# A change to a kernel

A Trainium2 kernel in raw Bass. Each change is traced through the code before it is run; then its result is given, and at the end why.

## The inputs

The reference program's inputs, by name, type and shape:

~~~text
L0_attn_x: float32 [4, 512, 256]
L0_attn_Wq_down: float32 [256, 48]
L0_attn_q_norm_w: float32 [48]
L0_attn_Wq_up: float32 [48, 2048]
L0_attn_Wq_rope: float32 [256, 1024]
L0_attn_Wkv_down: float32 [256, 64]
L0_attn_kv_norm_w: float32 [64]
L0_attn_Wk_up: float32 [64, 2048]
L0_attn_Wv_up: float32 [64, 2048]
L0_attn_Wk_rope: float32 [256, 1024]
L0_attn_Wout: float32 [2048, 256]
L0_ffn_gate_w: float32 [16, 256]
L0_ffn_W1: float32 [16, 176, 256]
L0_ffn_W2: float32 [16, 256, 176]
L0_ffn_W3: float32 [16, 176, 256]
L0_ffn_Ws1: float32 [352, 256]
L0_ffn_Ws2: float32 [256, 352]
L0_ffn_Ws3: float32 [352, 256]
L0_c: float32 [4, 256]
L0_wmod: float32 [256, 1536]
~~~

## The kernel

This version passes the check below. Parts that the changes do not touch are left out, as marked.

~~~python
from contextlib import ExitStack
import math
import numpy as np
import concourse.bass as bass
from concourse import mybir
F32 = mybir.dt.float32
F32R = mybir.dt.float32r
F16 = mybir.dt.float16
I32 = mybir.dt.int32
U32 = mybir.dt.uint32
ALU = mybir.AluOpType
ACT = mybir.ActivationFunctionType
AX_X = mybir.AxisListType.X
P = 128
NB, SEQ, D = 4, 512, 256
TB = SEQ // P
NT = NB * TB
KD = D // P
H, HD, RD = 16, 128, 64
QL, KL = 48, 64
# ... lines 21 to 24 left out
E, TOPK, EG, TOPG = 16, 4, 4, 2
# ... lines 26 to 34 left out
CYCLE = 4
# ... lines 36 to 42 left out
UNITS = H * TB
PAIRS = H // 2
AHEAD = 3
MAX_AHEAD = 2 * TB
SPARE = P - RD - QL
LATENTS = KL + QL
# ... lines 49 to 70 stand in the diff
assert AUX_N % 2 == 0
ASIDE = 1
LOGIT_ORDER = [b for b in range(NB) if b != ASIDE] + [ASIDE]
PADS = SLOT_TILES // NB
assert PADS * NB == SLOT_TILES
def program(nc, x, cT, wmod, wdn, wqup, wkup, wvup, wout, wrope, trig, eye, qnw_bc, kvw, kvw2, wgate, w13, w2,
            route, out):
    ctx = ExitStack()
    with ctx:
        def sb(name, shape, dt=F32):
            return ctx.enter_context(nc.sbuf_tensor(name, shape, dt))
        def sem(name):
            return ctx.enter_context(nc.semaphore(name))
# ... lines 84 to 101 left out
        def sb2(name, shape, dt=F32):
            return attention.enter_context(nc.sbuf_tensor(name, shape, dt))
# ... lines 104 to 116 left out
        lat_st = sb2("lat_st", [P, 2, 2, SEQ], F32R)
# ... lines 118 to 120 left out
        qk = sb2("qk", [P, RING, 2, 2, SEQ], F32R)
# ... lines 122 to 135 left out
        h_hl = sb1("h_hl", [P, 2, KD, SEQ], F32R)
# ... lines 137 to 150 left out
        h_f = sb1("h_f", [P, KD, SEQ])
        gabs, gsgn = h_f[:, 0, :], h_f[:, 1, :]
        wvup_s = sb1("wvup_s", [P, H, KL])
        kvw2_s = sb1("kvw2_s", [P, 1])
        xn = halves[:, 1, 0:2 * TB * D].rearrange("p (a t d) -> p a t d", a=2, t=TB)
        dsq = mod_o[:].rearrange("p a w n -> p (a w n)")[:, 0:2 * TB * (QL + KL)].rearrange("p (t n) -> p t n", t=2 * TB)
        def h_slot(b):
            return h_st if b == 0 else h_hl
        def ab_used(ab):
            return ab[0:KL].rearrange("p (h c) -> p h c", h=H)[:, :, 0:QL]
        def lat_slot(b):
# ... lines 162 to 169 stand in the diff
        p_hi = sb2("p_hi", [P, TB, SEQ], F16)
        p_lo = sb2("p_lo", [P, TB, SEQ], F16)
        oT = sb2("oT", [P, 2, 2, SEQ], F32R)
        y_gate = sb2("y_gate", [P, 2, 2, D])
# ... lines 174 to 234 left out
        ld_a, ld_b, ld_c, ld_d, ld_m, ld_v = (sem(n) for n in ("ld_a", "ld_b", "ld_c", "ld_d", "ld_m", "ld_v"))
        ld_x = [sem(f"ld_x{b}") for b in range(NB)]
        dve_c, pool_c = sem("dve_c"), sem("pool_c")
        c_exp, c_sil, mod_mm, mod_ev = sem("c_exp"), sem("c_sil"), sem("mod_mm"), sem("mod_ev")
        ab_mm, ab_ev = sem("ab_mm"), sem("ab_ev")
        m_mm, m_ev, g_mm, g_ev = sem("m_mm"), sem("m_ev"), sem("g_mm"), sem("g_ev")
        wr_h, wr_l, ab_h, ab_l = sem("wr_h"), sem("wr_l"), sem("ab_h"), sem("ab_l")
        zeroed = sem("zeroed")
        p_stat, p_rstd, p_xn, p_tr, p_h, p_hhi, p_hlo = (sem(n) for n in
            ("p_stat", "p_rstd", "p_xn", "p_tr", "p_h", "p_hhi", "p_hlo"))
        p_dn, p_ssq, p_rms, p_ncq, p_ctr, p_chi, p_clo, p_st, p_cst = (sem(n) for n in
            ("p_dn", "p_ssq", "p_rms", "p_ncq", "p_ctr", "p_chi", "p_clo", "p_st", "p_cst"))
        p_dnev = sem("p_dnev")
        staged_h, staged_l, p_st0 = sem("staged_h"), sem("staged_l"), sem("p_st0")
        filled = [sem("filled0"), sem("filled1")]
        s_score, s_max, s_exp, s_mm, s_sh, s_pv, s_norm, s_rinv = (sem(n) for n in
            ("s_score", "s_max", "s_exp", "s_mm", "s_sh", "s_pv", "s_norm", "s_rinv"))
        s_pl, v_h, v_l, log_set = (sem(n) for n in ("s_pl", "v_h", "v_l", "log_set"))
# ... lines 253 to 260 stand in the diff
        padded, pad_set, sent, masked, counted, listed, indexed, extended = (sem(n) for n in
            ("padded", "pad_set", "sent", "masked", "counted", "listed", "indexed", "extended"))
        z_x, z_hi, z_lo, z_h, z_sl, z_g, z_gt, z_gTc, z_y, z_zg = (sem(n) for n in
            ("z_x", "z_hi", "z_lo", "z_h", "z_sl", "z_g", "z_gt", "z_gTc", "z_y", "z_zg"))
        e_go, f_centred, f_h2p = sem("e_go"), sem("f_centred"), sem("f_h2p")
        z_now = sem("z_now")
        e_mul, e_sel, e_idx, e_yc = (sem(n) for n in ("e_mul", "e_sel", "e_idx", "e_yc"))
        ld_s = [sem(f"ld_s{j}") for j in range(CYCLE)]
        e_put = [sem(f"e_put{j}") for j in range(CYCLE)]
        ld_y = [sem(f"ld_y{j}") for j in range(PARTS_AHEAD)]
        y_half, y_sum, y_gat, y_add = sem("y_half"), sem("y_sum"), sem("y_gat"), sem("y_add")
        mb_st = [sem("mb_st0"), sem("mb_st1")]
        mb_ld = [sem("mb_ld0"), sem("mb_ld1")]
        ld_ws, ld_ws2, ld_w = sem("ld_ws"), sem("ld_ws2"), sem("ld_w")
        w_h, w_l, f_stat, f_rstd, f_h2, f_tr, f_h2T, f_lg, f_sg = (sem(n) for n in
            ("w_h", "w_l", "f_stat", "f_rstd", "f_h2", "f_tr", "f_h2T", "f_lg", "f_sg"))
        e_x, e_hi, e_lo, e_h, e_sl, e_g, e_gt, e_gTc, e_y = (sem(n) for n in
            ("e_x", "e_hi", "e_lo", "e_h", "e_sl", "e_g", "e_gt", "e_gTc", "e_y"))
        block = ctx.enter_context(nc.Block())
        def aux_count(i, k):
            return k + 1 if i is None else AUX_N * i + len(AUX_FIRST) + k + 1
        def aux_home(i, k):
            return aux_bank[(k if i is None else len(AUX_FIRST) + k) % 2]
        def read_out(i, t):
            if t[0] == "sh":
                return s_sh, head_count(i, t[1]) + 1
# ... lines 287 to 293 stand in the diff
        def head_count(i, s):
            return s if i is None else H * i + s
        def pair_count(i, r):
# ... lines 297 to 302 stand in the diff
            k = 0
            for u in range(UNITS):
                for t in AUX_AT[u]:
                    yield u, k, t
                    k += 1
        AUX_K = {t: k for u, k, t in aux_tasks()}
        def prep_batch(i, r):
            return i if r < PAIRS else (i + 1) % NB
# ... lines 311 to 322 left out
        def expert_steps(engine, step, look_up=None):
# ... lines 324 to 345 left out
        def _(sp):
# ... lines 347 to 349 left out
            for b in range(NB):
                sp.dma_start(xa[:, TB * (b + 1):TB * (b + 2), :],
                             x[SEQ * b:SEQ * (b + 1)].rearrange("(t p) d -> p t d", p=P)).then_inc(ld_x[b], 16)
# ... lines 353 to 359 left out
            def store_inputs(b):
                sp.wait_ge(p_hhi, b + 1)
                sp.wait_ge(p_hlo, b + 1)
                sp.dma_start(h_dram[b], h_slot(b)[:].bitcast(F32).rearrange("p a k t -> p (a k t)"))\
                    .then_inc(p_st0 if b == 0 else p_st, 16)
# ... lines 365 to 373 left out
            def stage_inputs(b):
                sp.dma_start(h_st[:].bitcast(F32).rearrange("p a k t -> p (a k t)"),
                             h_dram[bass.ds(b, 1)].rearrange("b p n -> (b p) n")).then_inc(staged_h, 16)
            def stage_latents(b, par):
# ... lines 378 to 403 stand in the diff
                sp.dma_start(lat_dram[b], lat_slot(b).bitcast(F32).rearrange("p a t -> p (a t)"))\
                    .then_inc(p_st0 if b == 0 else p_cst, 16)
            def store_modulations(b):
                sp.wait_ge(mb_ev, b + 1)
                sp.dma_start(mod_dram[b], mod_o[:, b % 2].rearrange("p a n -> p (a n)")).then_inc(mb_st[b % 2], 16)
            store_latents(1)
            store_latents(0)
            for b in range(2):
# ... lines 412 to 421 stand in the diff
            for q in mb_st:
# ... lines 423 to 444 stand in the diff
                    sp.wait_ge(*modulated(b - 2))
                sp.dma_start(modb[:, b % 2].rearrange("p a n -> p (a n)"), mod_dram[b]).then_inc(mb_ld[b % 2], 16)
                if b == 0:
# ... lines 448 to 485 left out
        def _(pe):
# ... lines 487 to 546 left out
            def aux(i, k, t):
                dst = aux_home(i, k)
                if i is None and k >= 2:
                    pe.wait_ge(*read_out(None, AUX_FIRST[k - 2]))
                elif i is not None and k >= 2:
                    pe.wait_ge(*read_out(i, (LAST if isinstance(i, int) else AUX_LIST)[k - 2]))
                elif i is not None:
                    kind, s = AUX_LIST[AUX_N - 2 + k]
                    pe.wait_ge(*read_out(i, (kind, s - (H if kind == "sh" else PAIRS))))
                if t[0] == "pr":
# ... lines 557 to 560 left out
                    of = slice(w * P, (w + 1) * P)
# ... lines 562 to 564 left out
                elif t[0] == "kl":
                    r = t[1]
                    if i is not None and r == PAIRS:
                        pe.wait_ge(staged_l, 16 * (i + 1))
                    g = r % PAIRS
                    par = 0 if i is None else prep_batch(i, r) % 2
# ... lines 571 to 573 left out
                elif t[0] == "sh":
                    s = t[1]
                    pe.wait_ge(s_max, (0 if i is None else UNITS * i) + TB * (s + 1))
                    for q in range(TB):
                        at = (TB * s + q) % MAXES
                        mm = pe.transpose(dst[0:1, q * P:(q + 1) * P], nmax[:, at:at + 1], ident[:])
                elif t[0] == "ot":
                    p = t[1]
                    pe.wait_ge(s_norm, H * i + 2 * p + 4)
                    for q in range(TB):
                        mm = pe.transpose(dst[:, q * P:(q + 1) * P], o_tok[:, p % 2, q, :], ident[:])
                else:
                    _, g, n = t
                    if n == 0:
                        pe.wait_ge(s_ol, pair_count(i, 2 * g + 1) + 3)
                    g2 = 2 * g % PAIRS
                    for q in range(2):
                        for pp in range(2):
                            tok = slice((2 * n + q) * P, (2 * n + q + 1) * P)
                            mm = mm3(dst[:, q * D:(q + 1) * D], oT[:, pp, 0, tok], oT[:, pp, 1, tok],
                                     mout[:, 0, g2 + pp, :],
                                     mout[:, 1, g2 + pp, :], pp == 0, pp == 1)
# ... lines 596 to 603 stand in the diff
                    pe.wait_ge(s_max, k - 1)
                pe.matmul(max_bank[q % 2][:], qk[:, s % RING, 0, 0, q * P:(q + 1) * P], qk[:, s % RING, 1, 0, :],
                          start=True, stop=True).then_inc(s_mm, 1)
# ... lines 607 to 612 stand in the diff
                elif w >= 2:
                    pe.wait_ge(s_exp, w - 1)
                tok = slice(c * P, (c + 1) * P)
                mm3(score_bank[w % 2][:], qk[:, s % RING, 1, 0, tok], qk[:, s % RING, 1, 1, tok],
                    qk[:, s % RING, 0, 0, :], qk[:, s % RING, 0, 1, :], True, True).then_inc(s_score, 1)
            def weigh_values(i, u):
                s, c = u // TB, u % TB
                pe.wait_ge(s_pl, UNITS * i + u + 1)
                if c == 0:
                    pe.wait_ge(s_norm, H * i + s + 1)
                for q in range(TB):
                    tok = slice(q * P, (q + 1) * P)
# ... lines 625 to 634 left out
            pe.wait_ge(wr_l, 1)
# ... lines 636 to 646 left out
            for q in range(4):
                if q >= 2:
                    pe.wait_ge(m_ev, q - 1)
                for pr in range(2 * q, 2 * q + 2):
                    for s in range(2):
                        mm = pe.matmul(out_bank[q % 2][s * KL:(s + 1) * KL, (pr % 2) * D:(pr % 2 + 1) * D],
                                       wvup_s[:, 2 * pr + s, :], wout_s[:, 2 * pr + s, :], start=True, stop=True)
                mm.then_inc(m_mm, 1)
# ... lines 655 to 669 stand in the diff
                    weigh_values(i, u)
                    score_max(i, u + MAX_AHEAD)
                    for t in AUX_AT[u]:
                        if t[0] == "sh":
                            aux(i, AUX_K[t], t)
                    score(i, u + AHEAD)
                    for t in AUX_AT[u]:
                        if t[0] != "sh":
                            aux(i, AUX_K[t], t)
            for k, t in enumerate(LAST):
                aux(NB, k, t)
            pe.wait_ge(s_x, PAIRS * NB + 4)
# ... lines 682 to 691 left out
            def logits(n):
# ... lines 693 to 695 left out
                for t in range(TB):
                    at = (LOGIT_ORDER[n] * TB + t) * E
# ... lines 698 to 717 left out
            def shared_position(t, par):
# ... lines 719 to 727 left out
                def turn(u, c):
                    if not within(u, NT):
                        return
                    pe.wait_ge(z_g, 2 * u + c + 1)
                    if not (static(u) and u == 0):
                        pe.wait_ge(z_gTc, 2 * u + c - 1)
                    turn_gated(c).then_inc(z_gt, 1)
# ... lines 735 to 784 left out
            def expert_position(n, j, experts):
# ... lines 786 to 799 left out
                if within(n + 2, SLOT_TILES):
                    m, par = n + 2, j % 2
# ... lines 802 to 809 left out
                if within(n + 1, SLOT_TILES):
                    m, par = n + 1, (j + 1) % 2
# ... lines 812 to 831 left out
        def _(dve):
# ... lines 833 to 868 left out
            def latents(b):
# ... lines 870 to 885 left out
            def split_latents(b):
# ... lines 887 to 889 left out
                dve.tensor_tensor(lat_slot(b)[:, 1, :], max_bank[b % 2][:], lat_slot(b)[:, 0, :].bitcast(F32),
                                  ALU.subtract).then_inc(p_clo, 1)
            statistics(0)
            dve.wait_ge(c_sil, 1)
            dve.tensor_copy(csil_bc[:].rearrange("p k b n -> p (k b) n"), csil[:].rearrange("p k b -> p (k b)")
                            .unsqueeze(2).to_broadcast([P, KD * NB, P])).then_inc(c_sil, 1)
# ... lines 896 to 919 left out
            for z in range(2):
                dve.wait_ge(ab_mm, z + 1)
                dve.scalar_tensor_tensor(
                    out=ab_f[:, z * 8 * QL:(z + 1) * 8 * QL].rearrange("p (h c) -> p h c", h=8),
                    in0=out_bank[z][0:KL, 0:8 * QL].rearrange("p (h c) -> p h c", h=8), scalar=kvw_s[:, 0:1],
                    in1=qnwb_s[:].unsqueeze(1).to_broadcast([KL, 8, QL]), op0=ALU.mult, op1=ALU.mult).then_inc(ab_ev, 1)
# ... lines 926 to 929 left out
            dve.tensor_tensor(wr_lo[:].rearrange("p k g n -> p (k g n)"), wr_raw,
                              wr_hi[:].bitcast(F32).rearrange("p k g n -> p (k g n)"), ALU.subtract).then_inc(wr_l, 1)
# ... lines 932 to 947 left out
            def value_weights():
                for q in range(4):
                    dve.wait_ge(m_mm, q + 1)
                    pair = slice(2 * q, 2 * q + 2)
                    dve.wait_ge(m_h, q + 1)
                    dve.scalar_tensor_tensor(out=mout[:, 1, pair, :], in0=out_bank[q % 2][:].rearrange("p (a n) -> p a n", a=2),
                                             scalar=kvw2_s[:, 0:1], in1=mout[:, 0, pair, :].bitcast(F32),
                                             op0=ALU.mult, op1=ALU.subtract).then_inc(m_ev, 1)
            dve.memset(o_tok[:, 1], 0.0).then_inc(s_norm, 1)
            dve.memset(vals[:, :, 0, KL:], V_UP)
            dve.memset(idle[:, 2:3], 0.0).then_inc(s_ol, 1)
            dve.memset(vals[:, :, 1, KL:], 0.0).then_inc(s_norm, 1)
# ... lines 960 to 975 stand in the diff
                    .then_inc(s_ol, 1)
            def gated(i, k, t):
                _, g, n = t
                dve.wait_ge(aux_done, aux_count(i, k))
                dve.wait_ge(s_x, op_count(i, g, n) + 1)
                dve.tensor_tensor(y_gate[:, n], aux_home(i, k)[:].rearrange("p (q n) -> p q n", q=2),
                                  gate[:, bass.ds(out_slot(i, g), 1), 0, :].to_broadcast([P, 2, D]),
                                  ALU.mult).then_inc(s_yg, 1)
            def row_max(i, k):
                q = k % TB
                dve.wait_ge(s_mm, (0 if i is None else UNITS * i) + k + 1)
                dve.tensor_reduce(nmax[:, k % MAXES:k % MAXES + 1], max_bank[q % 2][:], AX_X, ALU.max, negate=True)\
                    .then_inc(s_max, 1)
            def normalise(i, s):
                dve.wait_ge(s_pv, UNITS * i + TB * (s + 1))
                of_head = out_bank[s % 2][:, 0:TB * VW].rearrange("p (q c) -> p q c", q=TB)
                dve.reciprocal(rinv[:, s % 2, :].unsqueeze(2), of_head[:, :, KL:KL + 1]).then_inc(s_rinv, 1)
                dve.wait_ge(s_rinv, H * i + s + 1)
                hh = s % 2
                dve.tensor_tensor(o_tok[:, (s // 2) % 2, :, hh * KL:(hh + 1) * KL], of_head[:, :, 0:KL],
                                  rinv[:, s % 2, :].unsqueeze(2).to_broadcast([P, TB, KL]), ALU.mult).then_inc(s_norm, 1)
            dve.wait_ge(p_hhi, NB)
            dve.wait_ge(p_hlo, NB)
            turn(None, 0, AUX_FIRST[0])
            row_modulations(0)
            split_latents(2)
# ... lines 1002 to 1020 stand in the diff
            dve.wait_ge(v_h, 1)
            dve.scalar_tensor_tensor(out=vals[:, :, 1, 0:KL], in0=lat[:, :, 0:KL], scalar=V_UP, in1=vals[:, :, 0, 0:KL],
# ... lines 1023 to 1042 stand in the diff
                for t in range(first_b * TB, last_b * TB):
                    ins = dve.bn_stats(bst2[:, t, :], xa[:, TB + t, :])
                chain(ins)
# ... lines 1046 to 1048 left out
            dve.wait_ge(s_x, PAIRS * NB + 2)
            second_statistics(0, NB - 1)
            low_outputs(NB, 0, -1)
            gated(NB, 1, LAST[1])
            gated(NB, 2, LAST[2])
            dve.wait_ge(s_x, PAIRS * NB + 4)
# ... lines 1055 to 1061 stand in the diff
                for t in range(b * TB, (b + 1) * TB):
                    ins = dve.tensor_scalar(h2[:, t, 0:D], xa[:, TB + t, :], mv2[:, t, 0:1], rstd2[:, t:t + 1],
                                            ALU.subtract, ALU.mult)
# ... lines 1065 to 1069 left out
                chain(dve.tensor_tensor(rows, rows, modb[:, b % 2, 1:2, :].to_broadcast([P, TB, D]), ALU.mult))
                dve.tensor_tensor(rows, rows, modb[:, b % 2, 0:1, :].to_broadcast([P, TB, D]), ALU.add).then_inc(f_h2, 1)
            dve.wait_ge(w_h, 1)
            dve.tensor_tensor(w_lo[:, E:], w_raw[:, E:], w_hi[:, E:].bitcast(F32), ALU.subtract).then_inc(w_l, 1)
# ... lines 1074 to 1123 left out
            dve.tensor_tensor(h2[:, :, X_DEST:], rank, token_s.unsqueeze(2).to_broadcast([P, NT, E]), ALU.add).then_inc(extended, 1)
# ... lines 1125 to 1213 left out
            def expert_position(n, j):
                if within(n + 3, SLOT_TILES):
                    m, jm = n + 3, (j + 3) % CYCLE
                    dve.wait_ge(ld_s[jm], 16 * (over(m, CYCLE) + 1))
                    dve.tensor_tensor(chosen_by[:, jm], xs[:, jm, X_W:].rearrange("p (a e) -> p a e", a=2),
                                      owner[:, bass.ds(m, 1), :].to_broadcast([P, 2, E]), ALU.mult).then_inc(e_mul, 1)
# ... lines 1220 to 1222 left out
                    dve.tensor_tensor(x_hl[:, jm % 2, 1, :], x_bank[jm % 2][:, 0:D], x_hl[:, jm % 2, 0, :].bitcast(F32),
                                      ALU.subtract).then_inc(e_lo, 1)
                    dve.wait_ge(e_mul, m + 1)
                    dve.tensor_reduce(sel[:, jm], chosen_by[:, jm], AX_X, ALU.add).then_inc(e_sel, 1)
                if within(n + 2, SLOT_TILES):
                    m, jm, par = n + 2, (j + 2) % CYCLE, j % 2
# ... lines 1229 to 1234 left out
                    dve.scalar_tensor_tensor(out=g_s[:, par, :], in0=h_bank[par][:, FI:2 * FI], scalar=sel[:, jm, 0:1],
                                             in1=sl[:, par, :], op0=ALU.mult, op1=ALU.mult).then_inc(e_g, 1)
# ... lines 1237 to 1239 left out
                if within(n + 1, SLOT_TILES):
                    m, par = n + 1, (j + 1) % 2
# ... lines 1242 to 1244 left out
                    dve.tensor_copy(gT[:, par].rearrange("p c t -> p (c t)"), g_bank[par][0:FC, 0:2 * P]).then_inc(e_gTc, 1)
# ... lines 1246 to 1261 left out
        def _(act):
            act.wait_ge(ld_a, 48)
            act.activation(cexp[:], cT_s[:], ACT.Exp, scale=-1.0).then_inc(c_exp, 1)
            def split_latents(b):
                act.wait_ge(p_ctr, b + 1)
                if b > 1:
                    act.wait_ge(p_cst, 16 * (b - 1))
                act.activation(lat_slot(b)[:, 0], max_bank[b % 2][:], ACT.Copy).then_inc(p_chi, 1)
            for b in range(NB):
                act.wait_ge(p_h, KD * (b + 1))
                if b > 1:
                    act.wait_ge(p_st, 16 * (b - 1))
                act.activation(h_slot(b)[:, 0], h_f[:], ACT.Copy).then_inc(p_hhi, 1)
# ... lines 1275 to 1277 left out
            act.activation(wr_hi[:].rearrange("p k g n -> p (k g n)"), wr_raw, ACT.Copy).then_inc(wr_h, 1)
            act.wait_ge(ab_ev, 2)
            act.activation(ab_used(ab_hi), ab_f[:].rearrange("p (h c) -> p h c", h=H), ACT.Copy).then_inc(ab_h, 1)
            act.wait_ge(p_st, 16 * (NB - 1))
            split_latents(1)
            split_latents(2)
            split_latents(3)
# ... lines 1285 to 1298 stand in the diff
            def exponentials(i, u):
                act.wait_ge(s_score, (0 if i is None else UNITS * i) + u + 1)
                act.activation(p_hi[:, u % TB, :], score_bank[u % 2][:], ACT.Exp, bias=log_up[:, 0:1], scale=SCALE)
                if i is not None:
                    act.wait_ge(s_pl, UNITS * i + u - 1)
                elif u >= 2:
                    act.wait_ge(s_pl, u - 1)
# ... lines 1306 to 1344 stand in the diff
                act.wait_ge(f_lg, n + 1)
                act.activation(sg[:, b * TB:(b + 1) * TB, :], bank[(2, 5)[n % 2]][:, b * TB * E:(b + 1) * TB * E]
                               .rearrange("p (t e) -> p t e", t=TB), ACT.Exp, scale=-1.0).then_inc(f_sg, 1)
            for n in range(NB):
# ... lines 1349 to 1351 left out
                for k in range(KD):
                    ins = act.activation(h2T[:, n % 2, k, :], bank[(0, 3)[n % 2] + k][:], ACT.Copy)
# ... lines 1354 to 1358 left out
            act.activation(w_hi[:, E:], w_raw[:, E:], ACT.Copy).then_inc(w_h, 1)
# ... lines 1360 to 1362 left out
            def fetch(t):
                act.activation(x_now[:], h2[:, bass.ds(t, 1), 0:D].rearrange("p a n -> p (a n)"), ACT.Copy).then_inc(z_now, 1)
            fetch(0)
            def shared_position(t, par):
                if within(t + 2, NT):
# ... lines 1368 to 1370 left out
                    act.activation(x_hl[:, par, 0, :], x_bank[par][:, 0:D], ACT.Copy).then_inc(z_hi, 1)
# ... lines 1372 to 1379 left out
                if within(t, NT):
                    if static(t) and t == 0:
                        act.wait_ge(ld_w, 64)
                    act.activation(w_hi[:, bass.ds(t, 1)].rearrange("p a k n -> p (a k n)"),
                                   w_raw[:, bass.ds(t, 1)].rearrange("p a k n -> p (a k n)"), ACT.Copy).then_inc(w_h, 1)
            shared_steps(act, shared_position)
            def expert_position(n, j):
                if within(n + 3, SLOT_TILES):
                    m, par = n + 3, (j + 3) % 2
# ... lines 1389 to 1393 left out
                    act.activation(x_hl[:, par, 0, :], x_bank[par][:, 0:D], ACT.Copy).then_inc(e_hi, 1)
                if within(n + 2, SLOT_TILES):
                    m, par = n + 2, j % 2
# ... lines 1397 to 1401 left out
                    act.activation(sl[:, par, :], h_bank[par][:, 0:FI], ACT.Silu).then_inc(e_sl, 1)
                if within(n, SLOT_TILES):
# ... lines 1404 to 1406 left out
                    act.activation(ys[:, j], y_bank[j % 2][:, 0:D], ACT.Copy).then_inc(e_yc, 1)
            expert_steps(act, expert_position)
        @block.gpsimd
        def _(pool):
# ... lines 1411 to 1415 left out
            pool.memset(xa[:, 0:TB, :], 0.0).then_inc(s_x, 1)
            pool.memset(idle[:, 0:1], 0.0).then_inc(s_x, 1)
# ... lines 1418 to 1425 left out
            pool.memset(lat[:, :, LATENTS:], 0.0).then_inc(zeroed, 1)
# ... lines 1427 to 1430 left out
            def split_inputs(b):
                pool.wait_ge(p_hhi, b + 1)
                if b > 1:
                    pool.wait_ge(p_st, 16 * (b - 1))
                pool.tensor_tensor(h_slot(b)[:, 1].rearrange("p k t -> p (k t)"), h_f[:].rearrange("p k t -> p (k t)"),
                                   h_slot(b)[:, 0].bitcast(F32).rearrange("p k t -> p (k t)"), ALU.subtract).then_inc(p_hlo, 1)
# ... lines 1437 to 1450 left out
            def rotate(i, r):
                pool.wait_ge(s_turn, 2 * pair_count(i, r) + 2)
                pool.tensor_tensor(turns[:, 0, 0], turns[:, 0, 0], turns[:, 1, 0], ALU.subtract).then_inc(s_eo, 1)
                pool.tensor_tensor(turns[:, 0, 1], turns[:, 0, 1], turns[:, 1, 1], ALU.add).then_inc(s_eo, 1)
            def add_rows(i, t):
                _, g, n = t
                c = op_count(i, g, n)
                pool.wait_ge(s_yg, c + 1)
                pool.wait_ge(s_x, c + 2)
                pool.tensor_tensor(idle[:, 1:2], mhalf[:, 0:1], mhalf[:, 0:1], ALU.add)
# ... lines 1461 to 1480 stand in the diff
            with pool.Fori(0, NB) as i:
# ... lines 1482 to 1488 stand in the diff
            def second_deviations(n, tiles):
                pool.wait_ge(f_stat, n + 1)
                chain(pool.tensor_scalar(ve2[:, tiles], mv2[:, tiles, 1], EPS_LN, None, ALU.add))
                pool.tensor_tensor(rstd2[:, tiles], ve2[:, tiles], mhalf[:, 0:tiles.stop - tiles.start], ALU.pow).then_inc(f_rstd, 1)
            second_deviations(0, slice(0, (NB - 1) * TB))
            add_rows(NB, LAST[1])
            add_rows(NB, LAST[2])
            second_deviations(1, slice((NB - 1) * TB, NT))
            rows = h2[:, ASIDE * TB:(ASIDE + 1) * TB, 0:D]
            pool.wait_ge(mb_ld[ASIDE % 2], 16)
            pool.wait_ge(f_centred, 1)
            chain(pool.tensor_tensor(rows, rows, modb[:, ASIDE % 2, 1:2, :].to_broadcast([P, TB, D]), ALU.mult))
            pool.tensor_tensor(rows, rows, modb[:, ASIDE % 2, 0:1, :].to_broadcast([P, TB, D]), ALU.add).then_inc(f_h2p, 1)
# ... lines 1502 to 1538 left out
def lay_out(inputs):
    a = {k: np.asarray(v) for k, v in inputs.items()}
    def rows(w, n):
# ... lines 1542 to 1583 left out
~~~

## The check

Each version is built for the chip and then run in the instruction-level simulator with its race detector on. The run must end, and the outputs must be finite and agree with the reference within bounds. A version can fail by a data race, a semaphore race, a deadlock, NaN or inf, wrong values, a read of memory that it has not written, or a refusal by the build. The simulator fills memory that was never written with NaN and refuses most reads of bytes that still belong to an earlier tile.

## Change 1, to the kernel above

~~~diff
--- before.py
+++ after.py
@@ -49,22 +49,23 @@
 VW = KL + 2
 MAXES = 2 * TB
 RING = 4
-FILLS = 12
+FILLS = 10
+LEAD = 3
 P_UP, V_UP = 1024.0, 1024.0
 def aux_plan():
     at = {u: [] for u in range(UNITS)}
     for s in range(H):
         at[TB * s].append(("sh", s + 1))
     for p in range(PAIRS):
-        at[8 * p].append(("pr", 0, p + 2))
-        at[8 * p + 1].append(("pr", 1, p + 2))
-        at[8 * p + 2].append(("kl", p + 2))
+        at[8 * p].append(("pr", 0, p + LEAD))
+        at[8 * p + 1].append(("pr", 1, p + LEAD))
+        at[8 * p + 2].append(("kl", p + LEAD))
         at[8 * p + 5].append(("ot", p - 1))
     for g in range(PAIRS // 2):
         for n in range(2):
             at[16 * g + 7 + n].append(("op", g - 1, n))
     return at
-AUX_FIRST = [("pr", 0, 0), ("pr", 1, 0), ("kl", 0), ("pr", 0, 1), ("pr", 1, 1), ("kl", 1), ("sh", 0)]
+AUX_FIRST = [t for r in range(LEAD) for t in (("pr", 0, r), ("pr", 1, r), ("kl", r))] + [("sh", 0)]
 AUX_AT = aux_plan()
 AUX_LIST = [t for u in range(UNITS) for t in AUX_AT[u]]
 AUX_N = len(AUX_LIST)
@@ -162,8 +163,8 @@
             return lat_st[:, 0] if b == 0 else lat_hl
         first.close()
         turns = sb2("turns", [P, 2, 2, SEQ])
-        eo_hl = sb2("eo_hl", [P, 2, 2, SEQ], F32R)
-        kl_hl = sb2("kl_hl", [P, 2, SEQ], F32R)
+        rows_f = sb2("rows_f", [P, 2, 2, 2, SEQ])
+        kl_f = sb2("kl_f", [P, SEQ])
         nmax = sb2("nmax", [P, MAXES])
         rinv = sb2("rinv", [P, 2, TB])
         p_f = sb2("p_f", [P, 2, SEQ])
@@ -253,8 +254,8 @@
         spared, spare_c = sem("spared"), sem("spare_c")
         aux_done = sem("aux_done")
         s_ol, m_h = sem("s_ol"), sem("m_h")
-        s_turn, s_eo, s_eoh, s_eol, s_klh, s_kll, s_ot, s_yg, s_x = (sem(n) for n in
-            ("s_turn", "s_eo", "s_eoh", "s_eol", "s_klh", "s_kll", "s_ot", "s_yg", "s_x"))
+        s_turn, s_eo, s_hi, s_lo, s_kl, q_lat, s_ot, s_yg, s_x = (sem(n) for n in
+            ("s_turn", "s_eo", "s_hi", "s_lo", "s_kl", "q_lat", "s_ot", "s_yg", "s_x"))
         stored, mb_mm, mb_ev, ld_f = (sem(n) for n in
             ("stored", "mb_mm", "mb_ev", "ld_f"))
         ld_w2 = sem("ld_w2")
@@ -287,7 +288,7 @@
             if t[0] == "pr":
                 return s_turn, 2 * pair_count(i, t[2]) + t[1] + 1
             if t[0] == "kl":
-                return s_kll, pair_count(i, t[1]) + 1
+                return s_kl, pair_count(i, t[1]) + 1
             if t[0] == "ot":
                 return s_ol, pair_count(i, t[1]) + 3
             return s_yg, op_count(i, t[1], t[2]) + 1
@@ -297,6 +298,8 @@
             return r if i is None else PAIRS * i + r
         def fills(i, r):
             return 16 * FILLS * ((r // 2 if i is None else (PAIRS // 2) * i + r // 2) + 1)
+        def of_rows(x):
+            return slice(0, P) if x else slice(RD, P)
         def op_count(i, g, n):
             return PAIRS * i + 2 * (g + 1) + n
         def aux_tasks():
@@ -378,26 +381,30 @@
                 sp.dma_start(lat_st[:].bitcast(F32).rearrange("p z a t -> p z (a t)")[:, bass.ds(par, 1), :],
                              lat_dram[bass.ds(b, 1)].rearrange("b p n -> p b n")).then_inc(staged_l, 16)
             def fill(i, r):
-                done, base = filled[r % 2], 2 * (r % 2)
-                par = 0 if i is None else prep_batch(i, r) % 2
-                if i is None:
-                    sp.wait_ge(*((m_mm, 4) if r else (wr_l, 1)))
-                else:
-                    sp.wait_ge(s_score, UNITS * i + 8 * (r - 1))
-                latents = lat_st[KL:LATENTS].bitcast(F32).rearrange("p z a t -> p z (a t)")[:, bass.ds(par, 1), :]
-                qk_f, eo_f, kl_f = qk[:].bitcast(F32), eo_hl[:].bitcast(F32), kl_hl[:].bitcast(F32)
+                done, z = filled[r % 2], r % 2
+                copied = pair_count(i, r) + 1
+                if i is not None:
+                    sp.wait_ge(s_lo, 2 * H * i + 4 * (r - 1))
+                elif r == 2:
+                    sp.wait_ge(s_lo, 4)
+                sp.wait_ge(s_kl, copied)
                 for h in range(2):
-                    sp.dma_start(qk_f[SPARE:RD, base + h, 0].rearrange("p a t -> p (a t)").unsqueeze(1), latents).then_inc(done, 16)
-                sp.wait_ge(s_kll, pair_count(i, r) + 1)
-                for h in range(2):
-                    sp.dma_start(qk_f[SPARE:RD, base + h, 1], kl_f[h * KL:h * KL + QL]).then_inc(done, 16)
+                    sp.dma_start(rows_f[SPARE:RD, z, 1, h], kl_f[h * KL:h * KL + QL]).then_inc(done, 16)
                 for w in range(2):
-                    sp.wait_ge(s_eol, 2 * pair_count(i, r) + w + 1)
+                    sp.wait_ge(s_eo, 2 * pair_count(i, r) + w + 1)
                     for x in range(2):
                         for h in range(2):
-                            rows = slice(RD + 32 * w, RD + 32 * (w + 1))
-                            of = slice(32 * (2 * x + h), 32 * (2 * x + h + 1))
-                            sp.dma_start(qk_f[rows, base + h, x], eo_f[of, w]).then_inc(done, 16)
+                            sp.dma_start(rows_f[RD + 32 * w:RD + 32 * (w + 1), z, x, h],
+                                         turns[32 * (2 * x + h):32 * (2 * x + h + 1), 0, w]).then_inc(done, 16)
+            def fill_latents(i, s):
+                par = 0 if i is None else (i + 1) % 2
+                latents = lat_st[KL:LATENTS].bitcast(F32).rearrange("p z a t -> p z (a t)")[:, bass.ds(par, 1), :]
+                if i is None:
+                    sp.wait_ge(*((m_mm, 4) if s >= 2 else (wr_l, 1)))
+                else:
+                    sp.wait_ge(s_score, UNITS * i + TB * (s - RING + 1))
+                sp.dma_start(qk[SPARE:RD, s % RING, 0].bitcast(F32).rearrange("p a t -> p (a t)").unsqueeze(1), latents)\
+                    .then_inc(q_lat, 16)
             def store_latents(b):
                 sp.wait_ge(p_chi, b + 1)
                 sp.wait_ge(p_clo, b + 1)
@@ -412,10 +419,15 @@
                 store_modulations(b)
                 store_latents(2 + b)
             store_modulations(2)
+            fill_latents(None, 0)
+            fill_latents(None, 1)
             fill(None, 0)
             store_modulations(3)
             store_inputs(0)
             fill(None, 1)
+            fill_latents(None, 2)
+            fill_latents(None, 3)
+            fill(None, 2)
             sp.wait_ge(p_st, 16 * (NB - 1))
             sp.wait_ge(p_cst, 16 * (NB - 1))
             sp.wait_ge(p_st0, 32)
@@ -423,22 +435,29 @@
                 sp.wait_ge(q, 32)
             sp.wait_ge(pad_set, 3)
             with sp.Fori(0, NB) as i:
-                sp.wait_ge(filled[0], fills(i, 0))
-                sp.wait_ge(filled[1], fills(i, 1))
+                sp.wait_ge(q_lat, 16 * RING * (i + 1))
                 sp.wait_ge(aux_done, aux_count(i, 0))
                 stage_latents((i + 1) % NB, (i + 1) % 2)
-                for r in range(2, PAIRS - 1):
+                for r in range(LEAD, PAIRS - 1):
                     fill(i, r)
                 sp.wait_ge(aux_done, aux_count(i, AUX_K[("pr", 1, PAIRS - 1)]))
                 stage_inputs((i + 1) % NB)
-                for r in range(PAIRS - 1, PAIRS + 2):
-                    fill(i, r)
+                fill(i, PAIRS - 1)
+                fill(i, PAIRS)
+                sp.wait_ge(staged_l, 16 * (i + 1))
+                fill_latents(i, H)
+                fill(i, PAIRS + 1)
+                fill_latents(i, H + 1)
+                fill_latents(i, H + 2)
+                fill(i, PAIRS + 2)
+                fill_latents(i, H + 3)
                 sp.dma_start(slots[bass.ds(i * (PADS * P), PADS * P)].rearrange("(s p) n -> p s n", p=P),
                              pad[:].unsqueeze(1).to_broadcast([P, PADS, XW])).then_inc(padded, 16)
             sp.wait_ge(staged_h, 16 * NB)
             sp.wait_ge(staged_l, 16 * NB)
+            sp.wait_ge(q_lat, 16 * RING * (NB + 1))
             for z in range(2):
-                sp.wait_ge(filled[z], 16 * FILLS * (NB * PAIRS // 2 + 1))
+                sp.wait_ge(filled[z], fills(NB, LEAD - 1 - (LEAD - 1 - z) % 2))
             sp.wait_ge(s_x, PAIRS * NB + 4)
             for b in range(NB):
                 if b >= 2:
@@ -596,8 +615,10 @@
                 mm.then_inc(aux_done, 1)
             def score_max(i, k):
                 s, q = k // TB, k % TB
-                if q == 0 and s % 2 == 0:
-                    pe.wait_ge(filled[(s // 2) % 2], fills(i, s // 2))
+                if q == 0:
+                    pe.wait_ge(s_hi, 2 * (head_count(i, s) + 1))
+                    if s % H < RING:
+                        pe.wait_ge(q_lat, 16 * (RING * ((0 if i is None else i) + s // H) + s % H + 1))
                 if i is not None:
                     pe.wait_ge(s_max, UNITS * i + k - 1)
                 elif k >= 2:
@@ -607,6 +628,7 @@
             def score(i, w):
                 s, c = w // TB, w % TB
                 if c == 0:
+                    pe.wait_ge(s_lo, 2 * (head_count(i, s) + 1))
                     pe.wait_ge(s_sh, head_count(i, s) + 1)
                 if i is not None:
                     pe.wait_ge(s_exp, UNITS * i + w - 1)
@@ -655,15 +677,15 @@
             pe.wait_ge(p_clo, NB)
             pe.wait_ge(g_ev, NB)
             pe.wait_ge(mb_ev, NB)
-            pe.wait_ge(spared, 1)
+            pe.wait_ge(spared, 2)
             for k in range(MAX_AHEAD):
                 score_max(None, k)
             aux(None, len(AUX_FIRST) - 1, AUX_FIRST[-1])
             for w in range(AHEAD):
                 score(None, w)
             pe.wait_ge(m_ev, 4)
-            pe.wait_ge(s_kll, 2)
-            pe.wait_ge(spared, 3)
+            pe.wait_ge(s_kl, LEAD)
+            pe.wait_ge(spared, 4)
             pe.wait_ge(v_l, 1)
             with pe.Fori(0, NB) as i:
                 for u in range(UNITS):
@@ -960,16 +982,16 @@
             def turn(i, k, t):
                 _, w, r = t
                 src = aux_home(i, k)
+                if w == 0 and (i is not None or r > 0):
+                    dve.wait_ge(filled[(r - 1) % 2], fills(i, r - 1))
                 dve.wait_ge(aux_done, aux_count(i, k))
                 dve.tensor_tensor(turns[:, w, w], src[:], trig_s[:, 0], ALU.mult)
                 dve.tensor_tensor(turns[:, w, 1 - w], src[:], trig_s[:, 1], ALU.mult).then_inc(s_turn, 1)
-            def low_rotary(i, r, w):
-                dve.wait_ge(s_eoh, 2 * pair_count(i, r) + w + 1)
-                dve.tensor_tensor(eo_hl[:, w, 1, :], turns[:, 0, w], eo_hl[:, w, 0, :].bitcast(F32), ALU.subtract)\
-                    .then_inc(s_eol, 1)
-            def low_latents(i, k, r):
-                dve.wait_ge(s_klh, pair_count(i, r) + 1)
-                dve.tensor_tensor(kl_hl[:, 1, :], aux_home(i, k)[:], kl_hl[:, 0, :].bitcast(F32), ALU.subtract).then_inc(s_kll, 1)
+            def low_rows(i, s, x):
+                rows = of_rows(x)
+                dve.wait_ge(s_hi, 2 * head_count(i, s) + 2 - x)
+                dve.tensor_tensor(qk[rows, s % RING, x, 1, :], rows_f[rows, (s // 2) % 2, x, s % 2, :],
+                                  qk[rows, s % RING, x, 0, :].bitcast(F32), ALU.subtract).then_inc(s_lo, 1)
             def low_outputs(i, k, p):
                 dve.wait_ge(s_ot, pair_count(i, p) + 2)
                 dve.tensor_tensor(oT[:, p % 2, 1, :], aux_home(i, k)[:], oT[:, p % 2, 0, :].bitcast(F32), ALU.subtract)\
@@ -1002,19 +1024,20 @@
             turn(None, 1, AUX_FIRST[1])
             row_modulations(1)
             split_latents(3)
-            low_latents(None, 2, 0)
-            low_rotary(None, 0, 0)
-            low_rotary(None, 0, 1)
             row_modulations(2)
             turn(None, 3, AUX_FIRST[3])
             row_modulations(3)
             turn(None, 4, AUX_FIRST[4])
-            low_latents(None, 5, 1)
-            low_rotary(None, 1, 0)
-            low_rotary(None, 1, 1)
+            for s in range(2):
+                low_rows(None, s, 1)
+                low_rows(None, s, 0)
+            turn(None, 6, AUX_FIRST[6])
+            turn(None, 7, AUX_FIRST[7])
             for q in mb_st:
                 dve.wait_ge(q, 32)
             value_weights()
+            low_rows(None, 2, 1)
+            low_rows(None, 2, 0)
             for k in range(MAX_AHEAD):
                 row_max(None, k)
             dve.tensor_scalar(vals[:, :, 0, 0:KL], lat[:, :, 0:KL], V_UP, None, ALU.mult).then_inc(v_h, 1)
@@ -1023,20 +1046,16 @@
                                      op0=ALU.mult, op1=ALU.subtract).then_inc(v_l, 1)
             with dve.Fori(0, NB) as i:
                 for u in range(UNITS):
-                    r = u // 8 + 2
                     row_max(i, u + MAX_AHEAD)
                     for t in AUX_AT[u]:
                         if t[0] == "pr":
                             turn(i, AUX_K[t], t)
                         if t[0] == "op":
                             gated(i, AUX_K[t], t)
-                    if u % 8 == 3:
-                        low_rotary(i, r, 0)
-                    if u % 8 == 4:
-                        low_rotary(i, r, 1)
-                        low_latents(i, AUX_K[("kl", r)], r)
+                    if u % TB in (1, 2):
+                        low_rows(i, u // TB + LEAD, 2 - u % TB)
                     if u % 8 == 6:
-                        low_outputs(i, AUX_K[("ot", r - 3)], r - 3)
+                        low_outputs(i, AUX_K[("ot", u // 8 - 1)], u // 8 - 1)
                     if u % TB == TB - 1:
                         normalise(i, u // TB)
             def second_statistics(first_b, last_b):
@@ -1055,7 +1074,7 @@
             dve.wait_ge(s_norm, H * NB + 2)
             second_statistics(NB - 1, NB)
             for z in range(2):
-                dve.wait_ge(filled[z], 16 * FILLS * (NB * PAIRS // 2 + 1))
+                dve.wait_ge(filled[z], fills(NB, LEAD - 1 - (LEAD - 1 - z) % 2))
             for b in range(NB):
                 dve.wait_ge(f_rstd, 2 if b == NB - 1 else 1)
                 rows = h2[:, b * TB:(b + 1) * TB, 0:D]
@@ -1285,14 +1304,18 @@
             def shift_row(i, k, s):
                 act.wait_ge(aux_done, aux_count(i, k))
                 act.activation(qk[0:1, s % RING, 0, 1, :], aux_home(i, k)[0:1, :], ACT.Copy).then_inc(s_sh, 1)
-            def staging_free(i, r):
-                act.wait_ge(filled[(r - 1) % 2], fills(i, r - 1))
-            def high_rotary(i, r, w):
-                act.wait_ge(s_eo, 2 * pair_count(i, r) + w + 1)
-                act.activation(eo_hl[:, w, 0, :], turns[:, 0, w], ACT.Copy).then_inc(s_eoh, 1)
-            def high_latents(i, k, r):
+            def key_latents(i, k, r):
+                if i is not None or r > 0:
+                    act.wait_ge(filled[(r - 1) % 2], fills(i, r - 1))
                 act.wait_ge(aux_done, aux_count(i, k))
-                act.activation(kl_hl[:, 0, :], aux_home(i, k)[:], ACT.Copy).then_inc(s_klh, 1)
+                act.activation(kl_f[:], aux_home(i, k)[:], ACT.Copy).then_inc(s_kl, 1)
+            def high_rows(i, s, x):
+                rows = of_rows(x)
+                if x:
+                    act.wait_ge(filled[(s // 2) % 2], fills(i, s // 2))
+                    if i is not None:
+                        act.wait_ge(s_score, UNITS * i + TB * (s - RING + 1) + 1)
+                act.activation(qk[rows, s % RING, x, 0, :], rows_f[rows, (s // 2) % 2, x, s % 2, :], ACT.Copy).then_inc(s_hi, 1)
             def high_outputs(i, k, p):
                 act.wait_ge(aux_done, aux_count(i, k))
                 act.activation(oT[:, p % 2, 0, :], aux_home(i, k)[:], ACT.Copy).then_inc(s_ot, 1)
@@ -1306,39 +1329,38 @@
                 act.activation(p_f[:, u % 2, :], score_bank[u % 2][:], ACT.Exp, bias=log_up[:, 0:1], scale=SCALE)\
                     .then_inc(s_exp, 1)
             act.wait_ge(p_cst, 16 * (NB - 1))
-            high_latents(None, 2, 0)
-            for w in range(2):
-                high_rotary(None, 0, w)
-            staging_free(None, 1)
-            high_latents(None, 5, 1)
-            for w in range(2):
-                high_rotary(None, 1, w)
+            key_latents(None, 2, 0)
+            key_latents(None, 5, 1)
+            act.wait_ge(spared, 1)
+            for s in range(2):
+                high_rows(None, s, 1)
+                high_rows(None, s, 0)
+            key_latents(None, 8, 2)
             for q in mb_st:
                 act.wait_ge(q, 32)
             for q in range(4):
                 act.wait_ge(m_mm, q + 1)
                 act.activation(mout[:, 0, 2 * q:2 * q + 2, :], out_bank[q % 2][:].rearrange("p (a n) -> p a n", a=2),
                                ACT.Copy, scale=kvw2_s[:, 0:1]).then_inc(m_h, 1)
-            act.wait_ge(spared, 1)
+            act.wait_ge(spared, 2)
+            high_rows(None, 2, 1)
+            high_rows(None, 2, 0)
             shift_row(None, len(AUX_FIRST) - 1, 0)
             act.wait_ge(log_set, 1)
             for u in range(AHEAD):
                 exponentials(None, u)
-            act.wait_ge(spared, 2)
             with act.Fori(0, NB) as i:
                 for u in range(UNITS):
-                    r = u // 8 + 2
                     if u % TB == 0:
                         shift_row(i, AUX_K[("sh", u // TB + 1)], u // TB + 1)
                     exponentials(i, u + AHEAD)
-                    if u % 8 == 2:
-                        staging_free(i, r)
-                        high_rotary(i, r, 0)
+                    if u % TB in (1, 2):
+                        high_rows(i, u // TB + LEAD, 2 - u % TB)
                     if u % 8 == 3:
-                        high_rotary(i, r, 1)
-                        high_latents(i, AUX_K[("kl", r)], r)
+                        r = u // 8 + LEAD
+                        key_latents(i, AUX_K[("kl", r)], r)
                     if u % 8 == 5:
-                        high_outputs(i, AUX_K[("ot", r - 3)], r - 3)
+                        high_outputs(i, AUX_K[("ot", u // 8 - 1)], u // 8 - 1)
             high_outputs(NB, 0, -1)
             def gate_exponentials(n):
                 b = LOGIT_ORDER[n]
@@ -1461,20 +1483,23 @@
                 rows = xa[:, bass.ds(out_slot(i, g) * TB + 2 * n, 2), :]
                 pool.tensor_tensor(rows, rows, y_gate[:, n], ALU.add).then_inc(s_x, 1)
             def spare_rows(z):
-                of = qk[:, 2 * z:2 * z + 2].bitcast(F32)
-                pool.memset(of[0:SPARE], 0.0).then_inc(spare_c, 1)
-                pool.wait_ge(spare_c, z + 1)
-                pool.memset(of[0:1, :, 1, 0, :], 1.0).then_inc(spared, 1)
+                pool.memset(qk[0:SPARE, 2 * z:2 * z + 2, 0].bitcast(F32), 0.0).then_inc(spared, 1)
+            def key_rows():
+                pool.memset(rows_f[0:SPARE, :, 1], 0.0).then_inc(spare_c, 1)
+                pool.wait_ge(spare_c, 1)
+                pool.memset(rows_f[0:1, :, 1], 1.0).then_inc(spared, 1)
             def low_probs(i, u):
                 pool.wait_ge(s_exp, (0 if i is None else UNITS * i) + u + 1)
                 pool.tensor_tensor(p_lo[:, u % TB, :], p_f[:, u % 2, :], p_hi[:, u % TB, :], ALU.subtract).then_inc(s_pl, 1)
             pool.wait_ge(wr_h, 1)
             pool.wait_ge(wr_l, 1)
+            key_rows()
+            rotate(None, 0)
             spare_rows(0)
-            rotate(None, 0)
             rotate(None, 1)
             pool.wait_ge(m_mm, 4)
             spare_rows(1)
+            rotate(None, 2)
             pool.memset(oT[:, 0].bitcast(F32), 0.0).then_inc(spared, 1)
             for u in range(AHEAD):
                 low_probs(None, u)
@@ -1482,7 +1507,7 @@
                 for u in range(UNITS):
                     low_probs(i, u + AHEAD)
                     if u % 8 == 1:
-                        rotate(i, u // 8 + 2)
+                        rotate(i, u // 8 + LEAD)
                     for t in AUX_AT[u]:
                         if t[0] == "op":
                             add_rows(i, t)
~~~

### Trace

1. The diff by hunk.
 - Constants: `FILLS` 12→10, `LEAD = 3`; `AUX_FIRST` 7→10 entries.
 - Buffers: `eo_hl`, `kl_hl` replaced by `rows_f` (16384 B) and `kl_f` (2048 B).
 - Semaphores: `s_hi`, `s_lo`, `s_kl`, `q_lat` replace five old ones.
 - SP: `fill` writes `rows_f` from `kl_f` and `turns`; new `fill_latents` writes `qk[SPARE:RD, s % RING, 0]`; the issue order changes.
 - PE: `score_max` waits on `s_hi` and `q_lat`, `score` on `s_lo`.
 - DVE: `turn` waits on `filled`; `low_rows` is new.
 - ACT: `key_latents`, `high_rows` new; `spared` waits moved.
 - Pool: `key_rows` new, `spare_rows` narrowed, `rotate` lead 3.

2. Auxiliary banks. `AUX_N` = 16 + 32 + 8 = 56, even. Entry 8 (`kl` 2) sits in bank 0 and entry 9 (`sh` 0) in bank 1. Loop k=0 takes bank (10+0)%2 = 0; is `kl` 2 read by then? `pe.wait_ge(s_kl, LEAD)` before the loop closes it. k=1 takes bank 1, last used by `sh` 0; k=0 already waited for `s_sh` ≥ 1. The PE calls for entries 0 to 8 are left out.

3. Fill counts. One `fill` issues 2 latent DMAs and 2·2·2 = 8 rotary ones, so 10. `filled[0]`: r = 0, 2 and then four per batch, 18 in all; `fills(4, 2)` = 160·(16+1+1) = 18·160. `filled[1]`: r = 1 and sixteen more; `fills(4, 1)` = 17·160. Both agree. The next fill of a parity waits for `s_lo` of pair r-2, and that work waited for the full earlier count, so two groups never overlap on one semaphore.

4. `rows_f` coverage. Key rows 0:16 come from `key_rows` (zeros, then 1.0 in row 0 after `spare_c`), 16:64 from `kl_f`, 64:128 from `turns`. Query rows are read only at `slice(RD, P)`, all filled. The low key row 0 becomes 1-1 = 0, as required. `act.wait_ge(spared, 1)` precedes the first read of rows 0:16, so nothing unwritten is read here.

5. `turns` reuse. `turn` with w=0 overwrites `turns[:, 0, :]`, which fill DMAs of pair r-1 read; `dve.wait_ge(filled[(r - 1) % 2], fills(i, r - 1))` orders that. The w=1 half is read only by `rotate`, which precedes those fills through `s_eo`. `kl_f` has the same kind of wait in `key_latents`.

6. `qk` reuse. High rows of head s wait for `s_score` ≥ 64i + 4(s-3) + 1, past all four scores of head s-4; low rows follow through `s_hi`. For s=15 that is 49, and head 11 ended at 48. The removed ACT wait `spared` ≥ 2 after the prologue: `shift_row` for head 2 writes row 0 of slot 2, cleared by `spare_rows(1)`. Its `aux_done` comes from PE after `pe.wait_ge(spared, 4)`, so it is ordered.

7. Does the prologue deadlock? SP reaches `fill(None, 0)` after `store_modulations(2)`, needing `mb_ev` 3; DVE runs `row_modulations(2)` before turn 3, which waits for that fill. `row_modulations(3)` then frees `store_modulations(3)` and `fill(None, 1)`. `low_rows` of heads 0 and 1 follow ACT's `high_rows`, then turn 6 waits for `fill(None, 1)`, already reachable. `fill_latents(None, 2)` needs `m_mm` 4, which DVE's `value_weights` serves after turn 7. `fill(None, 2)` needs `s_lo` 4 and Pool's `rotate(None, 2)`. No cycle appears.

8. Loop order on SP: pair 8 needs `s_lo` 28 (head 13, u=42), `fill_latents(i, 16)` needs score 52 (u=48), pair 9 needs `s_lo` 32 (u=50), before turn 10 at u=56. This runs through.

9. Query-latent counts. Prologue issues four DMAs of +16 on `q_lat`, each batch four more; PE waits 16(4(i + s//16) + s%16 + 1). Head 0: 16; head 1: 32; head 16 of i=0: 80. The totals match. But are the intermediate values tied to particular DMAs?

10. SP issues `fill_latents(None, 0)` and `fill_latents(None, 1)` back to back; both wait only for `wr_l` ≥ 1, already met for the second. Both therefore can be in flight together on one semaphore. PE then waits `q_lat` ≥ 16 for head 0. The Trainium skill's DMA page says a DMA's semaphore counts up to 16 independent engine completions, that order on one issuing queue is not completion order, and that two DMAs in flight on one semaphore can fill each other's count. So, by this count alone, 16 may consist partly of the second DMA's increments.

11. Does another wait close it? For heads 0 and 1 it does: `s_hi` ≥ 2 reaches back to `filled[0]`, a different semaphore, but fed by DMAs that SP issued after both latent DMAs, on the same 16 engines. `fill_latents(None, 2)` and `(None, 3)` wait only for `m_mm` 4, which PE produced before `score_max`, so both may be in flight at head 2's wait for 48 and be counted for each other. SP's own full wait, `q_lat` ≥ 64(i+1), comes only at the loop head and does not order PE's partial waits.

12. The loop repeats it: `fill_latents(i, 17)` waits for score 56, issued by PE at u=52, while PE's wait for head 16 (80) stands at u=56. Nothing between makes DMA 16 complete before 17 is issued. Head 18's latents need score 60, issued after that wait.

13. By contrast, the printed DMA semaphores with intermediate waits keep one transfer or group outstanding: `filled` is split by parity, `mb_st` and `mb_ld` by parity, `p_st0` apart from `p_st`. `q_lat` alone has partial waits over overlapping transfers.

14. Space and overlay: growth is 18432 - 12288 = 6144 B after `first.close()`. The total and the overlaid buffers cannot be formed from the printed lines, and `key_rows` starts once `wr_h` and `wr_l` are set; an overlay conflict stays possible but undecided.

15. Weighing: data values and the flow of waits look sound, so a finite correct run is likely as far as timing goes. The fault on every schedule is the partial `q_lat` wait, met first at head 2's `score_max`; it is a wait that different increments can meet. The forecast is a semaphore race, with an overlay data race as the lesser possibility.

Verdict before the run: it fails with a semaphore race (chance of passing: 17 in 100).

### Result

The version failed with a data race.

~~~text
RaceCondition: Single-core race (core 0)
WRITE(rows_f) without proper synchronization with prior op READ(h_hl) that updates p_st to 48, but this WRITE only waited on p_st >= 32. The prior op is SDMA packets on HWDGE queue of SP (qSPDynamicHW) engines 0,1,2,3,4,5,6,7,8,9,10,11,12,13,14,15 (#18 on engine 0).
Prior Instruction I-76 :  SP DMACopy wait:S[p_hlo]>=4 out=[dt.float32@h_dram_set+786432:[[2048, 128], [1, 2048]]] in=[dt.float32@h_hl_set:[[2048, 128], [1, 2048]]] queue=qSPDynamicHW mode=Copy oob_is_err=True cce_op=AluOpType.bypass single_packet=False ant_dge_precooked=True  update:S[p_st]+=16
Current Instruction I-7035 :  PL Memset wait:S[wr_l]>=1 out=[dt.float32@rows_f_set+1024:[[4096, 16], [2048, 2], [1, 1024]]] mode=Const constant=0  update:S[spare_c]++1
~~~

## Trying a fix

The current instruction is Pool's memset in `key_rows`, writing `rows_f[0:SPARE, :, 1]`. The prior one is SP's `store_inputs(3)`, reading `h_hl` and bringing `p_st` to 48. Pool's last wait on it, in `split_inputs(3)`, is for 32; `wr_l` adds nothing. The new early `key_rows()` sets this off: the old `eo_hl` and `kl_hl` were first written by ACT, behind full `p_st` and `p_cst` waits. Pool is to wait for both: `lat_hl` likely lies there too. Waiting in Pool keeps the early fill. Separately, step 12 holds: partial `q_lat` waits can count another slot's DMA. One semaphore per ring slot leaves one transfer outstanding on each.

~~~diff
--- before.py
+++ after.py
@@ -255,6 +255,7 @@
         aux_done = sem("aux_done")
         s_ol, m_h = sem("s_ol"), sem("m_h")
-        s_turn, s_eo, s_hi, s_lo, s_kl, q_lat, s_ot, s_yg, s_x = (sem(n) for n in
-            ("s_turn", "s_eo", "s_hi", "s_lo", "s_kl", "q_lat", "s_ot", "s_yg", "s_x"))
+        s_turn, s_eo, s_hi, s_lo, s_kl, s_ot, s_yg, s_x = (sem(n) for n in
+            ("s_turn", "s_eo", "s_hi", "s_lo", "s_kl", "s_ot", "s_yg", "s_x"))
+        q_lat = [sem(f"q_lat{j}") for j in range(RING)]
         stored, mb_mm, mb_ev, ld_f = (sem(n) for n in
             ("stored", "mb_mm", "mb_ev", "ld_f"))
@@ -405,5 +406,5 @@
                     sp.wait_ge(s_score, UNITS * i + TB * (s - RING + 1))
                 sp.dma_start(qk[SPARE:RD, s % RING, 0].bitcast(F32).rearrange("p a t -> p (a t)").unsqueeze(1), latents)\
-                    .then_inc(q_lat, 16)
+                    .then_inc(q_lat[s % RING], 16)
             def store_latents(b):
                 sp.wait_ge(p_chi, b + 1)
@@ -436,5 +437,6 @@
             sp.wait_ge(pad_set, 3)
             with sp.Fori(0, NB) as i:
-                sp.wait_ge(q_lat, 16 * RING * (i + 1))
+                for q in q_lat:
+                    sp.wait_ge(q, 16 * (i + 1))
                 sp.wait_ge(aux_done, aux_count(i, 0))
                 stage_latents((i + 1) % NB, (i + 1) % 2)
@@ -456,5 +458,6 @@
             sp.wait_ge(staged_h, 16 * NB)
             sp.wait_ge(staged_l, 16 * NB)
-            sp.wait_ge(q_lat, 16 * RING * (NB + 1))
+            for q in q_lat:
+                sp.wait_ge(q, 16 * (NB + 1))
             for z in range(2):
                 sp.wait_ge(filled[z], fills(NB, LEAD - 1 - (LEAD - 1 - z) % 2))
@@ -619,5 +622,5 @@
                     pe.wait_ge(s_hi, 2 * (head_count(i, s) + 1))
                     if s % H < RING:
-                        pe.wait_ge(q_lat, 16 * (RING * ((0 if i is None else i) + s // H) + s % H + 1))
+                        pe.wait_ge(q_lat[s % RING], 16 * ((0 if i is None else i) + s // H + 1))
                 if i is not None:
                     pe.wait_ge(s_max, UNITS * i + k - 1)
@@ -1494,4 +1497,6 @@
             pool.wait_ge(wr_h, 1)
             pool.wait_ge(wr_l, 1)
+            pool.wait_ge(p_st, 16 * (NB - 1))
+            pool.wait_ge(p_cst, 16 * (NB - 1))
             key_rows()
             rotate(None, 0)
~~~

Pool's memset now follows all three input stores and all three latent stores, and neither wait depends on `key_rows` or `rotate`, so no cycle is expected. Each slot semaphore gets 16 in the prologue and 16 per batch, ending at 80, and its next DMA follows PE's wait through `s_score`. Three more semaphores are needed. The main risk is another overlay under the enlarged `rows_f` or the early `kl_f`. Chance of passing: 57 in 100.

The patched version passed the check.

The run confirms the patched version in the simulator; it was not run on a chip. The `p_st` wait cures the reported race. No run tested the `p_cst` wait or the `q_lat` hunks alone. That `lat_hl` lies there rests on left-out lines. Given up: `key_rows`, and Pool's work behind it, can no longer overlap those input and latent stores.

## Why change 1 failed

The deciding rule is in the code and the message: a write into reused bytes must be ordered after every access to their previous contents, here the DMA that still reads `h_hl`. `first.close()` releases the `sb1` bytes, and `rows_f` is allocated after it. Before the change Pool's early memsets went to `qk`, allocated before the close. The Trainium skill's DMA page adds that only the full increment means a transfer has finished.

For `q_lat` the rule is about what a wait counts: while a DMA that it counts may still be in flight, an increment that it did not count is safe only when ordered after the wait or after the increments that it counted. The latent DMA of head 17 had neither order against PE's wait for head 16.

A chip is exposed too: zeros or ones could reach `h_dram` if the memset overtakes the store (not run).

The trace in hindsight. Step 14 stopped short. It reached the place, "`key_rows` starts once `wr_h` and `wr_l` are set", then left the overlay "undecided". Step 4 had tested the first write of `rows_f` only for unwritten bytes, not for the previous owner of those bytes.

The exact addresses are not printed, but `h_hl = sb1(...)`, `first.close()` and `rows_f = sb2(...)` after it show that reuse is possible. ACT's full waits before its first staging write were the hint to compare with Pool's own waits.

Step 15 then called the flow of waits sound, which is false for Pool's memset, and ranked the `q_lat` race first and the overlay race lesser. The `q_lat` suspicion of step 12 is sound, but the failing run stopped on the overlay, so that run did not show it. The patched version removes it as well. The counts in steps 3, 6, 8 and 9 hold. Step 1 miscounts without effect on the verdict: the four new semaphores replace four old ones (`s_eoh`, `s_eol`, `s_klh`, `s_kll`), not five.

To carry over. When a change gives an overlaid buffer a new first writer on another engine, check that its first write is ordered after every access to the old buffer, a DMA's to its full semaphore count. The engine may wait on that semaphore itself or on a later signal from an engine that has waited; a wait made by the former writer's engine, with no signal from it to the new writer, orders nothing for the new one.
